# A change to a kernel

A Trainium2 kernel in raw Bass. Each change is traced through the code before it is run; then its result is given, and at the end why.

## The inputs

From the reference program:

~~~python
kernel_name = 'mk_prb_d1_jaxref_r8_3b51a7'
_drawn_inputs = setup_inputs
def setup_inputs(seed: int=0):
    np.random.seed(seed)
    _w = jnp.asarray
    def _L0_attn_setup():
        import jax, jax.numpy as jnp
        import numpy as np
        B, S, D, H = (2, 256, 256, 16)
        HD = D // H
        key = jax.random.key(seed)
        ks = jax.random.split(key, 5)
        scale = 0.02
        return {'hidden_states': jax.random.normal(ks[0], (B, S, D), dtype=jnp.float32), 'Wqkv_w': jax.random.normal(ks[1], (3 * D, D), dtype=jnp.float32) * scale, 'Wqkv_b': jax.random.normal(ks[2], (3 * D,), dtype=jnp.float32) * scale, 'out_w': jax.random.normal(ks[3], (D, D), dtype=jnp.float32) * scale, 'out_b': jax.random.normal(ks[4], (D,), dtype=jnp.float32) * scale}
    _L0_attn_in = _L0_attn_setup()
    def _L0_ffn_setup():
        import jax, jax.numpy as jnp
        import numpy as np
        CAP_FACTOR = 1.25
        MIN_CAPACITY = 4
        def _capacity(num_tokens, num_experts):
            cap = int(np.floor(CAP_FACTOR * num_tokens / num_experts))
            cap += cap % 2
            return max(cap, MIN_CAPACITY)
        key = jax.random.key(seed)
        k1, k2, k3, k4 = jax.random.split(key, 4)
        B, S, H, I, E = (4, 256, 256, 1024, 8)
        inputs = jax.random.normal(k1, (B, S, H), dtype=jnp.float32)
        gate_weight = jax.random.normal(k2, (E, H), dtype=jnp.float32) * np.sqrt(0.1 / H)
        wi = jax.random.normal(k3, (E, H, I), dtype=jnp.float32) * np.sqrt(0.1 / H)
        wo = jax.random.normal(k4, (E, I, H), dtype=jnp.float32) * np.sqrt(0.1 / I)
        return {'inputs': inputs, 'gate_weight': gate_weight, 'wi': wi, 'wo': wo}
    _L0_ffn_in = _L0_ffn_setup()
    _d = {'L0_attn_hidden_states': _L0_attn_in['hidden_states'], 'L0_attn_Wqkv_w': _L0_attn_in['Wqkv_w'], 'L0_attn_Wqkv_b': _L0_attn_in['Wqkv_b'], 'L0_attn_out_w': _L0_attn_in['out_w'], 'L0_attn_out_b': _L0_attn_in['out_b'], 'L0_ffn_gate_weight': _L0_ffn_in['gate_weight'], 'L0_ffn_wi': _L0_ffn_in['wi'], 'L0_ffn_wo': _L0_ffn_in['wo']}
    _x0 = _d['L0_attn_hidden_states']
    _d['L0_attn_hidden_states'] = jax.random.normal(jax.random.fold_in(jax.random.key(seed), 1), (4, 512, 256), dtype=_x0.dtype)
    del _x0
    return _d
def setup_inputs(seed=0):
    import zlib
    import numpy as np
    out = dict(_drawn_inputs(seed))
    spreads = {}
    factors = {'L0_attn_Wqkv_w': 8.0,
     'L0_attn_Wqkv_b': 7.451,
     'L0_attn_out_w': 5.837,
     'L0_attn_out_b': 12.34,
     'L0_ffn_gate_weight': 5.624,
     'L0_ffn_wi': 5.288,
     'L0_ffn_wo': 5.146}
    for name, (base, spread) in spreads.items():
        noise = np.random.default_rng([zlib.crc32(name.encode()), seed]).standard_normal(out[name].shape)
        drawn = base * np.exp(spread * noise) if base else spread * noise
        out[name] = jnp.asarray(drawn.astype(out[name].dtype))
    for name, factor in factors.items():
        out[name] = (out[name] * factor).astype(out[name].dtype)
    return out
~~~

## The kernel

This version passes the check below. Parts that the changes do not touch are left out, as marked.

~~~python
from contextlib import ExitStack
import concourse.bass as bass
from concourse import mybir
F32 = mybir.dt.float32
F32R = mybir.dt.float32r
BF16 = mybir.dt.bfloat16
I32 = mybir.dt.int32
ALU = mybir.AluOpType
ACT = mybir.ActivationFunctionType
AX_X = mybir.AxisListType.X
P = 128
Q_TERMS = (0, 0, 1, 1, 0, 2)
K_TERMS = (0, 1, 0, 1, 2, 0)
def before(index, limit):
    return index < limit if isinstance(index, int) else True
def after(index, limit):
    return index > limit if isinstance(index, int) else True
def transformer_block(nc, x_in, wqkv_in, bqkv_in, wo_in, bo_in, gate_in, wi_in, wout_in, out):
    B, S, D = x_in.shape
    T = B * S
    NT = T // P
    TB = S // P
    KT = D // P
    H = 16
    HD = D // H
    E, _, FF = wi_in.shape
    CAP = int(1.25 * T / E)
    CAP += CAP % 2
    FT = FF // P
    HALF = FT // 2
    SLOTS = E * CAP
    EPS = 1e-5
    SCALE = float(HD) ** -0.5
    NTERM = len(Q_TERMS)
    MAX_ROW = NTERM * HD
    ROWS = MAX_ROW + 2
    HG = 4
    GROUPS = B * H // HG
    PAIRS = GROUPS // 2
    GPB = H // HG
    ROW_TILES = [(r, min(P, CAP - r)) for r in range(0, CAP, P)]
    VG = D + E
    QK_TILES = 2 * KT
    RING = 3
    XT_BANKS = (0, 4)
    STACK = H * S
    assert S == 4 * P and D == 2 * P and FT == 8 and len(ROW_TILES) == 3 and GPB == 4 and HG * HD * 2 == P
    ctx = ExitStack()
    with ctx:
        def sem(name):
            return ctx.enter_context(nc.semaphore(name))
        base = (nc.sbuf_base + 31) // 32 * 32
        ARENA = 206 * 1024
        ctx.enter_context(nc.sbuf_tensor("arena", [P, ARENA // 4], F32))
        cursor = [0]
        def place(name, shape, dtype, at=None):
            size = 2 if dtype == BF16 else 4
            for n in shape[1:]:
                size *= n
            size = (size + 31) // 32 * 32
            offset = cursor[0] if at is None else at
            tensor = nc.alloc_sbuf_tensor_at(name, shape, dtype, offset=base + offset)
            if at is None:
                cursor[0] += size
                assert cursor[0] <= ARENA, (name, cursor[0])
            return tensor, offset + size
        def new(name, shape, dtype):
            return place(name, shape, dtype)[0]
# ... lines 69 to 74 left out
        stack = new("stack", [P, 4 * STACK], BF16)
        xT_h, at = place("xT_h", [P, B, KT, S], F32R, r_stack)
        xT_l, at = place("xT_l", [P, B, KT, S], F32R, at)
        r_second = r_stack + 4 * STACK
        wi_h, at = place("wi_h", [P, KT, FF], F32R, r_second)
        wi_l, at = place("wi_l", [P, KT, FF], F32R, at)
        wo_h, at = place("wo_h", [P, FT, D], F32R, at)
        wo_l, at = place("wo_l", [P, FT, D], F32R, at)
        assert at == r_second + 4 * STACK
        r_probs = cursor[0]
        gh, at = place("gh", [P, FT, CAP], F32R, r_probs)
        gl, at = place("gl", [P, FT, CAP], F32R, at)
        qkr, at = place("qkr", [P, 2, S], F32, at)
        parts, at = place("parts", [P, RING, 3, S], BF16, at)
# ... lines 89 to 96 left out
        poT, at = place("poT", [P, 2, S], F32, r_weights)
        ctx_sb, at = place("ctx_sb", [P, TB, P], F32, at)
        ctxT_h, at = place("ctxT_h", [P, S], F32R, at)
        ctxT_l, at = place("ctxT_l", [P, S], F32R, at)
        vslot, at = place("vslot", [P, 2, TB, HG, 32], F32, at)
        mrow, at = place("mrow", [32, 2, P], BF16, at)
        negm, at = place("negm", [P, 2, HG * TB], F32, at)
        mpart, at = place("mpart", [P, 2, 2, HG * TB], BF16, at)
        rsum, at = place("rsum", [P, 2, TB, HG], F32, at)
        assert at <= cursor[0]
        raw_wi = new("raw_wi", [P, KT, FF], F32)
        raw_wo = new("raw_wo", [P, FT, D], F32)
        zeros = place("zeros", [P, D], F32, cursor[0])[0]
# ... lines 110 to 117 left out
        t_a, at = place("t_a", [P, NT, E], F32, r_yT)
        t_b, at = place("t_b", [P, NT, E], F32, at)
        t_c, at = place("t_c", [P, NT, E], F32, at)
# ... lines 121 to 123 left out
        bvb, at = place("bvb", [P, KT, P], F32, r_rows)
        bvb_h, at = place("bvb_h", [P, KT, P], F32R, at)
        bvb_l, at = place("bvb_l", [P, KT, P], F32R, at)
        assert at <= cursor[0]
        ident = new("ident", [P, P], F32)
        identb = new("identb", [P, P], BF16)
        earlier = new("earlier", [P, P], BF16)
        onesb = new("onesb", [P, P], BF16)
# ... lines 132 to 158 left out
        ps = ctx.enter_context(nc.psum_tensor("ps", [P, 8, 512], F32))
        parts_d = nc.dram_tensor("parts_scratch", [B, 2, 3, D, S], BF16).ap()
        xd_d = nc.dram_tensor("slots_scratch", [SLOTS + T, D], F32).ap()
        yd_d = nc.dram_tensor("expert_rows_scratch", [SLOTS, D], F32).ap()
# ... lines 163 to 176 left out
        d_parts = [sem(f"d_parts{n}") for n in range(RING)]
# ... lines 178 to 182 left out
        d_xd, s_xdT, s_xdh, s_xdl = sem("d_xd"), sem("s_xdT"), sem("s_xdh"), sem("s_xdl")
        s_h, s_gelu, s_gh, s_gl = sem("s_h"), sem("s_gelu"), sem("s_gh"), sem("s_gl")
        s_y, s_yT, s_yb, s_yr, d_y = sem("s_y"), sem("s_yT"), sem("s_yb"), sem("s_yr"), sem("d_y")
        d_gather, s_wy, s_comb = sem("d_gather"), sem("s_wy"), sem("s_comb")
        d_stack = sem("d_stack")
        s_vz, s_vslot = sem("s_vz"), sem("s_vslot")
        s_smax, s_red, s_mhi, s_msplit = sem("s_smax"), sem("s_red"), sem("s_mhi"), sem("s_msplit")
        s_mT, s_mev = sem("s_mT"), sem("s_mev")
# ... lines 191 to 195 left out
        def piece(k, wi_t, wo_t):
            half = k % 2
            if k < 2:
                return wi_t[:, :, half * HALF * P:(half + 1) * HALF * P]
            return wo_t[:, half * HALF:(half + 1) * HALF, :]
# ... lines 201 to 204 left out
        N_QK = B * QK_TILES
        def stack_at(pair, is_k):
            p4 = pair % 4
            return p4 * 2 * HG * S + (p4 // 2) * STACK + (STACK if is_k else 0)
        def wait_used(eng, k, e):
            if k < 2:
                eng.wait_ge(s_h, FT * e + HALF * (k + 1))
            else:
                eng.wait_ge(s_yhalf if k == 2 else s_y, e + 1)
        LOADS_W, LOADS_SMALL = 4, 1
        STACK_LOADS = 2 * NTERM + 1
        block = ctx.enter_context(nc.Block())
        @block.sync
        def _(sp):
            for b in range(B):
                sp.dma_start(acc[:, b * TB:(b + 1) * TB, :], x_tiles[b]).then_inc(d_x[b], 16)
            def load_piece(k, e):
                if after(e, 0):
                    sp.wait_ge(w_lo[k], e)
                if k < 2:
                    src = wi_flat[:, bass.ds(e * KT, KT), (k % 2) * HALF * P:(k % 2 + 1) * HALF * P]
                else:
                    src = wout_flat[:, bass.ds(e * FT + (k % 2) * HALF, HALF), :]
                sp.dma_start(piece(k, raw_wi, raw_wo), src).then_inc(d_raw[k], 16)
            def load_rows(e):
                sp.wait_ge(s_xdT, e)
                sp.dma_start(xd[:, 0:2, :], xd_d[bass.ds(e * CAP, 2 * P), :].rearrange("(t p) d -> p t d", p=P)
                             ).then_inc(d_xd, 16)
                sp.dma_start(xd[0:CAP - 2 * P, 2, :], xd_d[bass.ds(e * CAP + 2 * P, CAP - 2 * P), :]).then_inc(d_xd, 16)
            def store_rows(e):
                sp.wait_ge(s_yr, 2 * e + 2)
                sp.dma_start(yd_d[bass.ds(e * CAP, 2 * P), :].rearrange("(t p) d -> p t d", p=P), y_rows[:, 0:2, :]
                             ).then_inc(d_y, 16)
                sp.dma_start(yd_d[bass.ds(e * CAP + 2 * P, CAP - 2 * P), :], y_rows[0:CAP - 2 * P, 2, :]).then_inc(d_y, 16)
            sp.wait_ge(d_x[B - 1], 16)
            for k in (0, 1, 2, 3):
                load_piece(k, 0)
            for n in range(N_QK):
                b, m = divmod(n, QK_TILES)
                sp.wait_ge(s_lo, n + 1)
                dst = parts_d[b, m // KT].rearrange("c (m p) s -> p c m s", p=P)[:, :, m % KT, :]
                sp.dma_start(dst, parts[:, n % RING, :, :]).then_inc(d_parts[n % RING], 16)
            load_piece(0, 1)
            load_piece(1, 1)
            load_rows(1)
            def expert(e):
                if before(e, E - 2):
                    load_rows(e + 2)
                if after(e, 0):
                    store_rows(e - 1)
                if before(e, E - 1):
                    load_piece(2, e + 1)
                    load_piece(3, e + 1)
                if before(e, E - 2):
                    load_piece(0, e + 2)
                    load_piece(1, e + 2)
            expert(0)
            with sp.Fori(1, E - 2) as e:
                expert(e)
            expert(E - 2)
            def load_stack(b):
                for which, terms in enumerate((Q_TERMS, K_TERMS)):
                    for r, part in enumerate(terms):
                        at = (b % 2) * 2 * STACK + which * STACK
                        dst = stack[r * HD:(r + 1) * HD, at:at + STACK].rearrange("p (h s) -> p h s", s=S)
                        src = parts_d[b, which, part].rearrange("(h d) s -> d h s", d=HD)
                        sp.dma_start(dst, src).then_inc(d_stack, 16)
                at = (b % 2) * 2 * STACK + STACK
                sp.dma_start(stack[MAX_ROW:ROWS, at:at + STACK].rearrange("r (n c) -> r n c", c=P),
                             onesb[0:2, :].unsqueeze(1).to_broadcast([2, STACK // P, P])).then_inc(d_stack, 16)
            for n in range(RING):
                sp.wait_ge(d_parts[n], 16 * ((N_QK - n + RING - 1) // RING))
            load_stack(0)
            expert(E - 1)
            store_rows(E - 1)
            wait_used(sp, 3, E - 1)
            sp.wait_ge(d_stack, 16 * STACK_LOADS)
            load_stack(1)
            def load_max(g, hg):
                sp.wait_ge(s_mev, g + 1)
                at = (g // GPB % 2) * 2 * STACK + hg * HG * S
                for r in range(2):
                    dst = stack[MAX_ROW + r:MAX_ROW + r + 1, at:at + HG * S].rearrange("r (c t) -> r c t", t=P)
                    sp.dma_start(dst, mrow[16 * r:16 * r + 16, g % 2, :]).then_inc(d_mrow[g % 2], 16)
            load_max(0, 0)
            for b in range(B):
                for hg in range(GPB):
# ... lines 292 to 294 left out
                    if hg == 3 and b + 2 < B:
                        sp.wait_ge(s_exp, 16 * GPB * (b + 1) + 2)
                        sp.wait_ge(d_stack, 16 * STACK_LOADS * (b + 2))
                        load_stack(b + 2)
                    if hg == 2 and b > 0:
                        sp.wait_ge(s_acc, GPB * b + 2)
                        sp.dma_start(out_tiles[b - 1], acc[:, (b - 1) * TB:b * TB, :]).then_inc(d_out, 16)
            sp.wait_ge(s_acc, GPB * B + 2)
# ... lines 303 to 341 left out
            def split_low(k, e):
                pool.wait_ge(w_hi[k], e + 1)
                pool.tensor_tensor(piece(k, wi_l, wo_l), piece(k, raw_wi, raw_wo), piece(k, wi_h, wo_h).bitcast(F32),
                                   ALU.subtract).then_inc(w_lo[k], 1)
# ... lines 346 to 349 left out
            def expert(e):
                split_low(3, e)
                if before(e, E - 1):
                    split_low(2, e + 1)
# ... lines 354 to 366 left out
            def copy_v(pair, u):
                g = 2 * pair + u
                if after(g, 1):
                    pool.wait_ge(s_pv, TB * g - TB)
                src = vg[:, bass.ds(pair // 2 * TB, TB), bass.ds(pair % 2 * 2 * HG * HD + u * HG * HD, HG * HD)]
                pool.tensor_copy(vslot[:, u, :, :, 0:HD], src.rearrange("p t (j c) -> p t j c", j=HG)
                                 ).then_inc(s_vslot, 1)
# ... lines 374 to 394 left out
        def _(act):
# ... lines 396 to 400 left out
            def weight_banks():
                for kt in range(KT):
                    yield wT_h[:, kt, 0:512], ps[:, 2 + kt, :]
                for kt in range(KT):
                    yield wT_h[:, kt, 512:512 + VG], ps[:, 4 + kt, 0:VG]
                yield woT_h[:], ps[:, 6, :].rearrange("p (k d) -> p k d", k=KT)
                yield b_cols[:], ps[:, 7, 0:3 * KT]
            def root(b):
                act.wait_ge(s_var, b + 1)
                act.activation(vare[:, b, :], vare[:, b, :], ACT.Sqrt).then_inc(s_root, 1)
# ... lines 411 to 415 left out
            def split_high(k, e):
                act.wait_ge(d_raw[k], 16 * e + 16)
                if after(e, 0):
                    wait_used(act, k, e - 1)
                act.activation(piece(k, wi_h, wo_h), piece(k, raw_wi, raw_wo), ACT.Copy).then_inc(w_hi[k], 1)
# ... lines 421 to 431 left out
            def middle_part(n):
                act.wait_ge(s_r, n + 1)
                act.activation(parts[:, n % RING, 1, :], qkr[:, n % 2, :], ACT.Copy).then_inc(s_mid, 1)
            for n in range(N_QK):
                act.wait_ge(s_qk, n + 1)
                if n >= 2:
                    act.wait_ge(s_r, n - 1)
                if n % 2:
                    if n >= RING:
                        act.wait_ge(d_parts[n % RING], 16 * (n // RING))
                    act.activation(parts[:, n % RING, 0, :], ps[:, 4 + n % 2, :], ACT.Identity,
                                   bias=b_cols[:, n % QK_TILES:n % QK_TILES + 1]).then_inc(s_hi_odd, 1)
# ... lines 444 to 449 left out
            middle_part(N_QK - 1)
            def rows_high(e):
                act.wait_ge(s_xdT, e + 1)
                if after(e, 0):
                    wait_used(act, 1, e - 1)
                act.activation(xdT_h[:], ps[:, 4:6, 0:CAP], ACT.Copy).then_inc(s_xdh, 1)
            def gelu(e, i):
                n = FT * e + i
                act.wait_ge(s_h, n + 1)
                if after(n, 1):
                    act.wait_ge(s_gl, n - 1)
                act.activation(g32[:, i % 2, :], ps[:, i % 2, 0:CAP], ACT.Gelu).then_inc(s_gelu, 1)
            def expert(e):
                for i in range(FT):
                    gelu(e, i)
                    if i == 1:
                        split_high(3, e)
                    if i == 5 and before(e, E - 1):
                        split_high(0, e + 1)
                if before(e, E - 1):
                    split_high(1, e + 1)
                    rows_high(e + 1)
                    split_high(2, e + 1)
                act.wait_ge(s_y, e + 1)
                if after(e, 0):
                    act.wait_ge(s_yb, e)
                act.activation(yT[:], ps[:, 2:4, 0:CAP], ACT.Copy).then_inc(s_yT, 1)
            rows_high(0)
            expert(0)
            with act.Fori(1, E - 1) as e:
                expert(e)
            expert(E - 1)
            def turn_max(g, u):
                act.wait_ge(s_mT, g + 1)
                act.activation(mrow[:, u, :], ps[0:32, 7, 0:P // 2].bitcast(BF16), ACT.Copy).then_inc(s_mev, 1)
            def take_out(g, u):
                act.wait_ge(s_pv, TB * g + TB)
                if after(g, 1):
                    act.wait_ge(s_pt, g - 1)
                act.activation(poT[:, u, :], ps[:, 6, :], ACT.Copy).then_inc(s_po, 1)
            def context_high(q):
                act.wait_ge(s_cT, q + 1)
                act.activation(ctxT_h[:], ps[:, 7, :], ACT.Copy).then_inc(s_cTh, 1)
            def group(p, u):
                g = 2 * p + u
                for st in range(TB):
                    if after(g, 0):
                        act.wait_ge(s_pv, TB * g + st + 1 - TB)
                    for j in range(HG):
                        n = 16 * g + HG * st + j
                        act.wait_ge(s_st, n + 1)
                        act.activation(probs[:, st, j, :], ps[:, 4 + j % 2, :], ACT.Exp, scale=SCALE
                                       ).then_inc(s_exp, 1)
                    if st == 0 and after(g, 0):
                        take_out(g - 1, 1 - u)
                    if st == 1 and (u == 0 or before(p, PAIRS - 1)):
                        turn_max(g + 1, 1 - u)
                if u == 0 and after(p, 0):
                    context_high(p - 1)
            act.sem_inc(s_exp, 2)
            act.wait_ge(s_vz, 2)
            turn_max(0, 0)
            act.wait_ge(s_gl, FT * E)
            wait_used(act, 3, E - 1)
            group(0, 0)
            group(0, 1)
            with act.Fori(1, PAIRS - 1) as p:
                group(p, 0)
# ... lines 518 to 523 left out
        def _(dve):
            ln, route = [0], [0]
            def chain(counter, semaphore, instruction):
                instruction.then_inc(semaphore, 1)
                counter[0] += 1
                dve.wait_ge(semaphore, counter[0])
            def statistics(b):
                dve.wait_ge(d_x[b], 16)
                for t in range(TB):
                    last = dve.bn_stats(stats[:, t, :], acc[:, b * TB + t, :])
                chain(ln, s_ln, last)
                for t in range(TB):
                    last = dve.bn_aggr(mv[:, b, t, :], stats[:, t, :])
                chain(ln, s_ln, last)
                dve.tensor_scalar(vare[:, b, :], mv[:, b, :, 1], EPS, None, ALU.add).then_inc(s_var, 1)
            def normalise_tokens(b):
                dve.wait_ge(s_root, b + 1)
                chain(ln, s_ln, dve.reciprocal(rstd[:, b, :], vare[:, b, :]))
                for t in range(TB):
                    last = dve.tensor_scalar(xn[:, b * TB + t, :], acc[:, b * TB + t, :], mv[:, b, t, 0:1],
                                             rstd[:, b, t:t + 1], ALU.subtract, ALU.mult)
                last.then_inc(s_xn, 1)
            def weight_banks():
                for kt in range(KT):
                    yield wT_l[:, kt, 0:512], ps[:, 2 + kt, :], wT_h[:, kt, 0:512]
                for kt in range(KT):
                    yield wT_l[:, kt, 512:512 + VG], ps[:, 4 + kt, 0:VG], wT_h[:, kt, 512:512 + VG]
                yield woT_l[:], ps[:, 6, :].rearrange("p (k d) -> p k d", k=KT), woT_h[:]
# ... lines 552 to 576 left out
            def per_tile(column):
                return column[:].unsqueeze(2).to_broadcast([P, NT, E])
            def per_expert(row):
                return row[:, :].unsqueeze(1).to_broadcast([P, NT, E])
# ... lines 581 to 601 left out
            def weights_of_tokens():
                chain(route, s_route, dve.tensor_scalar(keep[:], c_b[:], float(CAP), None, ALU.is_lt))
                dve.tensor_tensor(from_slot[:], c_c[:], keep[:], ALU.mult).then_inc(s_index, 1)
                dve.wait_ge(s_exp8, 1)
                chain(route, s_route, dve.tensor_reduce(c_a[:], t_b[:], AX_X, ALU.add))
                chain(route, s_route, dve.reciprocal(weight[:], c_a[:]))
                dve.tensor_tensor(weight[:], weight[:], keep[:], ALU.mult).then_inc(s_index, 1)
            def split_low(k, e):
                dve.wait_ge(w_hi[k], e + 1)
                dve.tensor_tensor(piece(k, wi_l, wo_l), piece(k, raw_wi, raw_wo), piece(k, wi_h, wo_h).bitcast(F32),
                                  ALU.subtract).then_inc(w_lo[k], 1)
            def low_part(n):
                dve.wait_ge(s_mid, n + 1)
                dve.tensor_tensor(parts[:, n % RING, 2, :], qkr[:, n % 2, :], parts[:, n % RING, 1, :], ALU.subtract
                                  ).then_inc(s_lo, 1)
            for n in range(N_QK):
                dve.wait_ge(s_qkf, n + 1)
                if n % 2 == 0:
                    if n >= RING:
                        dve.wait_ge(d_parts[n % RING], 16 * (n // RING))
                    dve.tensor_copy(parts[:, n % RING, 0, :], qkf[:, n % 2, :]).then_inc(s_hi_even, 1)
                dve.wait_ge(s_hi_odd if n % 2 else s_hi_even, n // 2 + 1)
                if n >= 2:
                    dve.wait_ge(s_lo, n - 1)
                dve.tensor_tensor(qkr[:, n % 2, :], qkf[:, n % 2, :], parts[:, n % RING, 0, :], ALU.subtract
                                  ).then_inc(s_r, 1)
                if n:
                    low_part(n - 1)
                if n in (12, 14):
                    split_low(n // 2 - 6, 0)
            low_part(N_QK - 1)
            weights_of_tokens()
            def rows_low(e):
                dve.wait_ge(s_xdh, e + 1)
                dve.tensor_tensor(xdT_l[:], ps[:, 4:6, 0:CAP], xdT_h[:].bitcast(F32), ALU.subtract
                                  ).then_inc(s_xdl, 1)
            def rows_back(e):
                dve.wait_ge(s_yb, e + 1)
                if after(e, 0):
                    dve.wait_ge(d_y, 32 * e)
                dve.tensor_copy(y_rows[:, 0:2, :], ps[:, 6, :].rearrange("p (t d) -> p t d", d=D)).then_inc(s_yr, 1)
                dve.tensor_copy(y_rows[0:CAP - 2 * P, 2, :], ps[0:CAP - 2 * P, 7, 0:D]).then_inc(s_yr, 1)
            def expert(e):
                for i in range(FT):
                    n = FT * e + i
                    dve.wait_ge(s_gelu, n + 1)
                    if i % HALF == 0 and after(e, 0):
                        wait_used(dve, 2 + i // HALF, e - 1)
                    dve.tensor_copy(gh[:, i, :], g32[:, i % 2, :]).then_inc(s_gh, 1)
                    dve.wait_ge(s_gh, n + 1)
                    dve.tensor_tensor(gl[:, i, :], g32[:, i % 2, :], gh[:, i, :].bitcast(F32), ALU.subtract
                                      ).then_inc(s_gl, 1)
                    if i == 3 and after(e, 0):
                        rows_back(e - 1)
                    if i == 6 and before(e, E - 1):
                        split_low(0, e + 1)
                if before(e, E - 1):
                    split_low(1, e + 1)
                    rows_low(e + 1)
            rows_low(0)
            expert(0)
            with dve.Fori(1, E - 1) as e:
                expert(e)
            expert(E - 1)
            rows_back(E - 1)
            dve.sem_inc(s_acc, 2)
            def reduce_max(g, u, c):
                dve.wait_ge(s_smax, 8 * g + c + 1)
                col = c // 2 * TB + c % 2 * 2
                dve.tensor_reduce(negm[:, u, col:col + 2], ps[:, 2 * (c % 2):2 * (c % 2) + 2, :], AX_X, ALU.max,
                                  negate=True).then_inc(s_red, 1)
            def split_max(g, u):
                dve.wait_ge(s_red, 8 * g + 8)
                if after(g, 1):
                    dve.wait_ge(s_mT, g - 1)
                dve.tensor_copy(mpart[:, u, 0, :], negm[:, u, :]).then_inc(s_mhi, 1)
                dve.wait_ge(s_mhi, g + 1)
                dve.tensor_tensor(mpart[:, u, 1, :], negm[:, u, :], mpart[:, u, 0, :], ALU.subtract
                                  ).then_inc(s_msplit, 1)
            def normalise(g, u):
                dve.wait_ge(s_pt, g + 1)
                rows = ps[:, 7, :].rearrange("p (i j c) -> p i j c", i=TB, j=HG)
                dve.reciprocal(rsum[:, u], rows[:, :, :, HD]).then_inc(s_rs, 1)
                dve.wait_ge(s_rs, g + 1)
                dst = ctx_sb[:, :, u * HG * HD:(u + 1) * HG * HD].rearrange("p i (j c) -> p i j c", j=HG)
                dve.tensor_tensor(dst, rows[:, :, :, 0:HD], rsum[:, u].unsqueeze(3).to_broadcast([P, TB, HG, HD]),
                                  ALU.mult).then_inc(s_ctx, 1)
            def context_low(q):
                dve.wait_ge(s_cTh, q + 1)
                dve.tensor_tensor(ctxT_l[:], ps[:, 7, :], ctxT_h[:].bitcast(F32), ALU.subtract).then_inc(s_cTl, 1)
            def accumulate(q, half):
                dve.wait_ge(s_op, 2 * q + half + 1)
                tiles = acc[:, bass.ds(q // 2 * TB + 2 * half, 2), :]
                dve.tensor_tensor(tiles, ps[:, 7, :].rearrange("p (i d) -> p i d", i=2), tiles, ALU.add
                                  ).then_inc(s_acc, 1)
            def group(p, u):
                g = 2 * p + u
                more = before(p, PAIRS - 1)
                for st in range(TB):
                    if more:
                        reduce_max(g + 2, u, 2 * st)
                        reduce_max(g + 2, u, 2 * st + 1)
                    if st == 0 and u == 1 and after(p, 0):
                        accumulate(p - 1, 0)
                    if st == 2 and after(g, 0):
                        normalise(g - 1, 1 - u)
                if more:
                    split_max(g + 2, u)
                if u == 0 and after(p, 0):
                    context_low(p - 1)
                if u == 1 and after(p, 0):
                    accumulate(p - 1, 1)
            for g in range(2):
                for c in range(8):
                    reduce_max(g, g, c)
                split_max(g, g)
            group(0, 0)
            group(0, 1)
            dve.wait_ge(s_comb, B)
            with dve.Fori(1, PAIRS - 1) as p:
                group(p, 0)
                group(p, 1)
# ... lines 724 to 730 left out
        def _(pe):
            pe.wait_ge(s_const, 4)
            pe.wait_ge(d_w, 16 * LOADS_W)
            def turn(dst, src, identity):
                return pe.transpose(dst, src, identity)
            def product(dst, w_parts, x_parts, first, last):
                (wh, wl), (xh, xl) = w_parts, x_parts
                pe.matmul(dst, wh, xh, start=first, stop=False)
                pe.matmul(dst, wl, xh, start=False, stop=False)
                return pe.matmul(dst, wh, xl, start=False, stop=last)
# ... lines 741 to 755 left out
            def turn_tokens(b):
                pe.wait_ge(s_xn, b + 1)
                if b >= 2:
                    pe.wait_ge(s_xTl, b - 1)
                for kt in range(KT):
                    for t in range(TB):
                        last = turn(ps[:, XT_BANKS[b % 2] + kt, t * P:(t + 1) * P], xn[:, b * TB + t, kt * P:(kt + 1) * P], ident[:])
                last.then_inc(s_xT, 1)
# ... lines 764 to 785 left out
            def count():
                pe.wait_ge(s_oneh, 1)
                pe.matmul(ps[:, 6, 256:256 + P], hot, onesb[:], start=True, stop=True).then_inc(s_count, 1)
            def rank():
                pe.wait_ge(s_countb, 1)
                pe.wait_ge(s_mask, 5)
                pe.matmul(ps[:, 6, 0:NT * E], earlier[:], hot, start=True, stop=False)
                pe.matmul(ps[:, 6, 0:NT * E], countsb[:], tiles_before[:], start=False, stop=True).then_inc(s_rank, 1)
            for n in range(N_QK):
                b, m = divmod(n, QK_TILES)
# ... lines 796 to 802 left out
                    pe.wait_ge(s_xTl, B)
                for kt in range(KT):
                    col = slice(m * P, (m + 1) * P)
                    last = product(ps[:, 4 + n % 2, :], (wT_h[:, kt, col], wT_l[:, kt, col]),
                                   (xT_h[:, b, kt, :], xT_l[:, b, kt, :]), kt == 0, kt == KT - 1)
                last.then_inc(s_qk, 1)
            def turn_rows(e):
                if after(e, 0):
                    pe.wait_ge(d_xd, 32 * e)
                else:
                    pe.wait_ge(d_xd0, 32)
                if after(e, 0):
                    pe.wait_ge(s_xdl, e)
                for kt in range(KT):
                    for r, (at, rows) in enumerate(ROW_TILES):
                        last = turn(ps[:, 4 + kt, at:at + rows], xd[0:rows, r, kt * P:(kt + 1) * P], ident[0:rows, 0:rows])
                last.then_inc(s_xdT, 1)
            def turn_back(e):
                pe.wait_ge(s_yT, e + 1)
                if after(e, 0):
                    pe.wait_ge(s_yr, 2 * e)
                for r, (at, rows) in enumerate(ROW_TILES):
                    for kt in range(KT):
                        to = r % 2 * D + kt * P
                        last = turn(ps[0:rows, 6 + r // 2, to:to + P], yT[:, kt, at:at + rows], ident[:])
                last.then_inc(s_yb, 1)
            def expert(e):
                for i in range(FT):
                    n = FT * e + i
                    if i % HALF == 0:
                        pe.wait_ge(w_lo[i // HALF], e + 1)
                    if i == 0:
                        pe.wait_ge(s_xdl, e + 1)
                    if after(n, 1):
                        pe.wait_ge(s_gelu, n - 1)
                    for kt in range(KT):
                        col = slice(i * P, (i + 1) * P)
                        last = product(ps[:, i % 2, 0:CAP], (wi_h[:, kt, col], wi_l[:, kt, col]),
                                       (xdT_h[:, kt, :], xdT_l[:, kt, :]), kt == 0, kt == KT - 1)
                    last.then_inc(s_h, 1)
                    if i == 2 and after(e, 0):
                        turn_back(e - 1)
                    if i == 5 and before(e, E - 1):
                        turn_rows(e + 1)
                if after(e, 0):
                    pe.wait_ge(s_yT, e)
                for i in range(FT):
                    if i % HALF == 0:
                        pe.wait_ge(w_lo[2 + i // HALF], e + 1)
                    pe.wait_ge(s_gl, FT * e + i + 1)
                    for m in range(KT):
                        col = slice(m * P, (m + 1) * P)
                        last = product(ps[:, 2 + m, 0:CAP], (wo_h[:, i, col], wo_l[:, i, col]),
                                       (gh[:, i, :], gl[:, i, :]), i == 0, i == FT - 1)
                    if i == HALF - 1:
                        last.then_inc(s_yhalf, 1)
                last.then_inc(s_y, 1)
            pe.wait_ge(s_qkf, N_QK)
            pe.wait_ge(s_vg, NT)
            turn_rows(0)
            expert(0)
            with pe.Fori(1, E - 1) as e:
                expert(e)
            expert(E - 1)
            turn_back(E - 1)
            pe.wait_ge(s_gelu, FT * E)
            pe.wait_ge(s_yT, E)
            pe.wait_ge(s_xdl, E)
            pe.wait_ge(s_yr, 2 * E)
            woT_hf, woT_lf = (m[:].rearrange("p k d -> p (k d)") for m in (woT_h, woT_l))
            def max_scores(p, u, c):
                n = 8 * (2 * p + u) + c
                if after(n, 1):
                    pe.wait_ge(s_red, n - 1)
                at = (u * HG + c // 2) * S
                for i in range(2):
                    col = at + (c % 2 * 2 + i) * P
                    last = pe.matmul(ps[:, 2 * (c % 2) + i, :], stack[0:MAX_ROW, bass.ds(stack_at(p, False) + col, P)],
                                     stack[0:MAX_ROW, bass.ds(stack_at(p, True) + at, S)], start=True, stop=True)
                last.then_inc(s_smax, 1)
            def turn_max(g, u):
                pe.wait_ge(s_msplit, g + 1)
                turn(ps[0:2 * HG * TB, 7, 0:P // 2].bitcast(BF16), mpart[:, u].rearrange("p r c -> p (r c)"), identb[:]
                     ).then_inc(s_mT, 1)
            def scores(p, u, st, j):
                n = 16 * (2 * p + u) + HG * st + j
                pe.wait_ge(s_exp, n + 1)
                at = (u * HG + j) * S
                pe.matmul(ps[:, 4 + j % 2, :], stack[0:ROWS, bass.ds(stack_at(p, True) + at + st * P, P)],
                          stack[0:ROWS, bass.ds(stack_at(p, False) + at, S)], start=True, stop=True).then_inc(s_st, 1)
            def weigh(g, u, st):
                pe.wait_ge(s_exp, 16 * g + HG * st + HG + 2)
                if st == 0:
                    pe.wait_ge(s_vslot, g + 1)
                    if after(g, 0):
                        pe.wait_ge(s_po, g)
                for j in range(HG):
                    last = pe.matmul(ps[32 * j:32 * j + 32, 6, :], vslot[:, u, st, j, :], probs[:, st, j, :],
                                     start=(st == 0), stop=(st == TB - 1))
                last.then_inc(s_pv, 1)
            def turn_out(g, u):
                pe.wait_ge(s_po, g + 1)
                for i in range(TB):
                    last = turn(ps[:, 7, i * P:(i + 1) * P], poT[:, u, i * P:(i + 1) * P], ident[:])
                last.then_inc(s_pt, 1)
            def turn_context(q):
                pe.wait_ge(s_ctx, 2 * q + 2)
                for i in range(TB):
                    last = turn(ps[:, 7, i * P:(i + 1) * P], ctx_sb[:, i, :], ident[:])
                last.then_inc(s_cT, 1)
            def project(q, half):
                rows = bass.ds(q % 2 * D, D)
                for i in range(2):
                    col = slice((2 * half + i) * P, (2 * half + i + 1) * P)
                    last = product(ps[:, 7, i * D:(i + 1) * D], (ctxT_h[:, col], ctxT_l[:, col]),
                                   (woT_hf[:, rows], woT_lf[:, rows]), True, True)
                last.then_inc(s_op, 1)
            def group(p, u):
                g = 2 * p + u
                more = before(p, PAIRS - 1)
                if more and u == 0:
                    pe.wait_ge(d_stack, 16 * STACK_LOADS * ((p + 1) // 2 + 1))
                pe.wait_ge(d_mrow[u], 32 * p + 32)
                for st in range(TB):
                    for j in range(HG):
                        scores(p, u, st, j)
                        if j % 2 and more:
                            max_scores(p + 1, u, 2 * st + j // 2)
                        if j == 1:
                            if st:
                                weigh(g, u, st - 1)
                            elif after(g, 0):
                                weigh(g - 1, 1 - u, TB - 1)
                    if st == 0 and u == 1 and after(p, 0):
                        pe.wait_ge(s_cTh, p)
                        pe.wait_ge(s_cTl, p)
                        project(p - 1, 0)
                    if st == 1 and (u == 0 or more):
                        pe.wait_ge(s_mev, g + 1)
                        if after(g, 1):
                            pe.wait_ge(s_ctx, g - 1)
                        if after(p, 0):
                            pe.wait_ge(s_acc, 2 * p + u)
                        turn_max(g + 1, 1 - u)
                    if st == 2 and after(g, 0):
                        if u == 0 or more:
                            pe.wait_ge(s_mev, g + 2)
                        else:
                            pe.wait_ge(s_acc, 2 * p + 1)
                        turn_out(g - 1, 1 - u)
                    if st == 3 and u == 0 and after(p, 0):
                        turn_context(p - 1)
                    if st == 3 and u == 1 and after(p, 0):
                        pe.wait_ge(s_ctx, g)
                        project(p - 1, 1)
            pe.wait_ge(d_stack, 16 * STACK_LOADS)
            for u in range(2):
                for c in range(8):
                    max_scores(0, u, c)
                    if u == 1 and c == 3:
                        turn_max(0, 0)
            group(0, 0)
            group(0, 1)
            with pe.Fori(1, PAIRS - 1) as p:
                group(p, 0)
                group(p, 1)
            group(PAIRS - 1, 0)
# ... lines 970 to 979 left out
_INS = ["L0_attn_hidden_states", "L0_attn_Wqkv_w", "L0_attn_Wqkv_b", "L0_attn_out_w", "L0_attn_out_b",
        "L0_ffn_gate_weight", "L0_ffn_wi", "L0_ffn_wo"]
def kernel(**inputs):
# ... lines 983 to 988 left out
    for name in _INS:
        a = _np.ascontiguousarray(inputs[name])
        arrays[f"in_{name}"] = a
        args.append(nc.dram_tensor(f"in_{name}", a.shape, _mybir.dt.from_np(a.dtype), kind="ExternalInput").ap())
    shape = arrays["in_" + _INS[0]].shape
    args.append(nc.dram_tensor("out_0", shape, _mybir.dt.float32, kind="ExternalOutput").ap())
# ... lines 995 to 998 left out
~~~

## The check

Each version is built for the chip and then run in the instruction-level simulator with its race detector on. The run must end, and the outputs must be finite and agree with the reference within bounds. A version can fail by a data race, a semaphore race, a deadlock, NaN or inf, wrong values, a read of memory that it has not written, or a refusal by the build. The simulator fills memory that was never written with NaN and refuses most reads of bytes that still belong to an earlier tile.

## Change 1, to the kernel above

~~~diff
--- before.py
+++ after.py
@@ -100,6 +100,7 @@
         ctxT_l, at = place("ctxT_l", [P, S], F32R, at)
         vslot, at = place("vslot", [P, 2, TB, HG, 32], F32, at)
         mrow, at = place("mrow", [32, 2, P], BF16, at)
+        negm_row = place("negm_row", [P, 2 * HG * TB], F32, at)[0]
         negm, at = place("negm", [P, 2, HG * TB], F32, at)
         mpart, at = place("mpart", [P, 2, 2, HG * TB], BF16, at)
         rsum, at = place("rsum", [P, 2, TB, HG], F32, at)
@@ -236,6 +237,16 @@
                 sp.dma_start(yd_d[bass.ds(e * CAP, 2 * P), :].rearrange("(t p) d -> p t d", p=P), y_rows[:, 0:2, :]
                              ).then_inc(d_y, 16)
                 sp.dma_start(yd_d[bass.ds(e * CAP + 2 * P, CAP - 2 * P), :], y_rows[0:CAP - 2 * P, 2, :]).then_inc(d_y, 16)
+            def load_stack(b):
+                for which, terms in enumerate((Q_TERMS, K_TERMS)):
+                    for r, part in enumerate(terms):
+                        at = (b % 2) * 2 * STACK + which * STACK
+                        dst = stack[r * HD:(r + 1) * HD, at:at + STACK].rearrange("p (h s) -> p h s", s=S)
+                        src = parts_d[b, which, part].rearrange("(h d) s -> d h s", d=HD)
+                        sp.dma_start(dst, src).then_inc(d_stack, 16)
+                at = (b % 2) * 2 * STACK + STACK
+                sp.dma_start(stack[MAX_ROW:ROWS, at:at + STACK].rearrange("r (n c) -> r n c", c=P),
+                             onesb[0:2, :].unsqueeze(1).to_broadcast([2, STACK // P, P])).then_inc(d_stack, 16)
             sp.wait_ge(d_x[B - 1], 16)
             for k in (0, 1, 2, 3):
                 load_piece(k, 0)
@@ -247,6 +258,9 @@
             load_piece(0, 1)
             load_piece(1, 1)
             load_rows(1)
+            for n in range(RING):
+                sp.wait_ge(d_parts[n], 16 * ((N_QK - n + RING - 1) // RING))
+            load_stack(0)
             def expert(e):
                 if before(e, E - 2):
                     load_rows(e + 2)
@@ -262,19 +276,6 @@
             with sp.Fori(1, E - 2) as e:
                 expert(e)
             expert(E - 2)
-            def load_stack(b):
-                for which, terms in enumerate((Q_TERMS, K_TERMS)):
-                    for r, part in enumerate(terms):
-                        at = (b % 2) * 2 * STACK + which * STACK
-                        dst = stack[r * HD:(r + 1) * HD, at:at + STACK].rearrange("p (h s) -> p h s", s=S)
-                        src = parts_d[b, which, part].rearrange("(h d) s -> d h s", d=HD)
-                        sp.dma_start(dst, src).then_inc(d_stack, 16)
-                at = (b % 2) * 2 * STACK + STACK
-                sp.dma_start(stack[MAX_ROW:ROWS, at:at + STACK].rearrange("r (n c) -> r n c", c=P),
-                             onesb[0:2, :].unsqueeze(1).to_broadcast([2, STACK // P, P])).then_inc(d_stack, 16)
-            for n in range(RING):
-                sp.wait_ge(d_parts[n], 16 * ((N_QK - n + RING - 1) // RING))
-            load_stack(0)
             expert(E - 1)
             store_rows(E - 1)
             wait_used(sp, 3, E - 1)
@@ -631,6 +632,23 @@
                     split_low(n // 2 - 6, 0)
             low_part(N_QK - 1)
             weights_of_tokens()
+            def reduce_max(g, u, c):
+                dve.wait_ge(s_smax, 8 * g + c + 1)
+                col = c // 2 * TB + c % 2 * 2
+                dve.tensor_reduce(negm[:, u, col:col + 2], ps[:, 2 * (c % 2):2 * (c % 2) + 2, :], AX_X, ALU.max,
+                                  negate=True).then_inc(s_red, 1)
+            def split_max(g, u):
+                dve.wait_ge(s_red, 8 * g + 8)
+                if after(g, 1):
+                    dve.wait_ge(s_mT, g - 1)
+                dve.tensor_copy(mpart[:, u, 0, :], negm[:, u, :]).then_inc(s_mhi, 1)
+                dve.wait_ge(s_mhi, g + 1)
+                dve.tensor_tensor(mpart[:, u, 1, :], negm[:, u, :], mpart[:, u, 0, :], ALU.subtract
+                                  ).then_inc(s_msplit, 1)
+            def first_max(e, half):
+                dve.wait_ge(s_smax, 2 * e + half + 1)
+                dve.tensor_reduce(negm_row[:, bass.ds(e * TB + 2 * half, 2)], ps[:, 4:6, :], AX_X, ALU.max, negate=True
+                                  ).then_inc(s_red, 1)
             def rows_low(e):
                 dve.wait_ge(s_xdh, e + 1)
                 dve.tensor_tensor(xdT_l[:], ps[:, 4:6, 0:CAP], xdT_h[:].bitcast(F32), ALU.subtract
@@ -651,6 +669,8 @@
                     dve.wait_ge(s_gh, n + 1)
                     dve.tensor_tensor(gl[:, i, :], g32[:, i % 2, :], gh[:, i, :].bitcast(F32), ALU.subtract
                                       ).then_inc(s_gl, 1)
+                    if i in (1, 4):
+                        first_max(e, i // 4)
                     if i == 3 and after(e, 0):
                         rows_back(e - 1)
                     if i == 6 and before(e, E - 1):
@@ -662,22 +682,10 @@
             expert(0)
             with dve.Fori(1, E - 1) as e:
                 expert(e)
+            split_max(0, 0)
             expert(E - 1)
             rows_back(E - 1)
             dve.sem_inc(s_acc, 2)
-            def reduce_max(g, u, c):
-                dve.wait_ge(s_smax, 8 * g + c + 1)
-                col = c // 2 * TB + c % 2 * 2
-                dve.tensor_reduce(negm[:, u, col:col + 2], ps[:, 2 * (c % 2):2 * (c % 2) + 2, :], AX_X, ALU.max,
-                                  negate=True).then_inc(s_red, 1)
-            def split_max(g, u):
-                dve.wait_ge(s_red, 8 * g + 8)
-                if after(g, 1):
-                    dve.wait_ge(s_mT, g - 1)
-                dve.tensor_copy(mpart[:, u, 0, :], negm[:, u, :]).then_inc(s_mhi, 1)
-                dve.wait_ge(s_mhi, g + 1)
-                dve.tensor_tensor(mpart[:, u, 1, :], negm[:, u, :], mpart[:, u, 0, :], ALU.subtract
-                                  ).then_inc(s_msplit, 1)
             def normalise(g, u):
                 dve.wait_ge(s_pt, g + 1)
                 rows = ps[:, 7, :].rearrange("p (i j c) -> p i j c", i=TB, j=HG)
@@ -711,10 +719,7 @@
                     context_low(p - 1)
                 if u == 1 and after(p, 0):
                     accumulate(p - 1, 1)
-            for g in range(2):
-                for c in range(8):
-                    reduce_max(g, g, c)
-                split_max(g, g)
+            split_max(1, 1)
             group(0, 0)
             group(0, 1)
             dve.wait_ge(s_comb, B)
@@ -806,13 +811,24 @@
                     last = product(ps[:, 4 + n % 2, :], (wT_h[:, kt, col], wT_l[:, kt, col]),
                                    (xT_h[:, b, kt, :], xT_l[:, b, kt, :]), kt == 0, kt == KT - 1)
                 last.then_inc(s_qk, 1)
+            def turn_max(g, u):
+                pe.wait_ge(s_msplit, g + 1)
+                turn(ps[0:2 * HG * TB, 7, 0:P // 2].bitcast(BF16), mpart[:, u].rearrange("p r c -> p (r c)"), identb[:]
+                     ).then_inc(s_mT, 1)
+            def first_max(e, half):
+                if after(e, 0) or half:
+                    pe.wait_ge(s_red, 2 * e + half)
+                for i in range(2):
+                    last = pe.matmul(ps[:, 4 + i, :], stack[0:MAX_ROW, bass.ds(e * S + (2 * half + i) * P, P)],
+                                     stack[0:MAX_ROW, bass.ds(e * S + STACK, S)], start=True, stop=True)
+                last.then_inc(s_smax, 1)
             def turn_rows(e):
                 if after(e, 0):
                     pe.wait_ge(d_xd, 32 * e)
                 else:
                     pe.wait_ge(d_xd0, 32)
                 if after(e, 0):
-                    pe.wait_ge(s_xdl, e)
+                    pe.wait_ge(s_red, 2 * e)
                 for kt in range(KT):
                     for r, (at, rows) in enumerate(ROW_TILES):
                         last = turn(ps[:, 4 + kt, at:at + rows], xd[0:rows, r, kt * P:(kt + 1) * P], ident[0:rows, 0:rows])
@@ -840,6 +856,13 @@
                         last = product(ps[:, i % 2, 0:CAP], (wi_h[:, kt, col], wi_l[:, kt, col]),
                                        (xdT_h[:, kt, :], xdT_l[:, kt, :]), kt == 0, kt == KT - 1)
                     last.then_inc(s_h, 1)
+                    if i in (1, 3):
+                        if not after(e, 0):
+                            pe.wait_ge(d_stack, 16 * STACK_LOADS)
+                        first_max(e, i // 3)
+                    if i == 6 and not before(e, E - 1):
+                        pe.wait_ge(s_yr, 2 * E - 2)
+                        turn_max(0, 0)
                     if i == 2 and after(e, 0):
                         turn_back(e - 1)
                     if i == 5 and before(e, E - 1):
@@ -867,7 +890,7 @@
             turn_back(E - 1)
             pe.wait_ge(s_gelu, FT * E)
             pe.wait_ge(s_yT, E)
-            pe.wait_ge(s_xdl, E)
+            pe.wait_ge(s_red, 2 * E)
             pe.wait_ge(s_yr, 2 * E)
             woT_hf, woT_lf = (m[:].rearrange("p k d -> p (k d)") for m in (woT_h, woT_l))
             def max_scores(p, u, c):
@@ -880,10 +903,6 @@
                     last = pe.matmul(ps[:, 2 * (c % 2) + i, :], stack[0:MAX_ROW, bass.ds(stack_at(p, False) + col, P)],
                                      stack[0:MAX_ROW, bass.ds(stack_at(p, True) + at, S)], start=True, stop=True)
                 last.then_inc(s_smax, 1)
-            def turn_max(g, u):
-                pe.wait_ge(s_msplit, g + 1)
-                turn(ps[0:2 * HG * TB, 7, 0:P // 2].bitcast(BF16), mpart[:, u].rearrange("p r c -> p (r c)"), identb[:]
-                     ).then_inc(s_mT, 1)
             def scores(p, u, st, j):
                 n = 16 * (2 * p + u) + HG * st + j
                 pe.wait_ge(s_exp, n + 1)
@@ -955,12 +974,6 @@
                     if st == 3 and u == 1 and after(p, 0):
                         pe.wait_ge(s_ctx, g)
                         project(p - 1, 1)
-            pe.wait_ge(d_stack, 16 * STACK_LOADS)
-            for u in range(2):
-                for c in range(8):
-                    max_scores(0, u, c)
-                    if u == 1 and c == 3:
-                        turn_max(0, 0)
             group(0, 0)
             group(0, 1)
             with pe.Fori(1, PAIRS - 1) as p:
~~~

### Trace

1. The hunks, in order.
- Allocation: `negm_row` [P, 32] F32 at the offset of `negm`, with `at` not advanced.
- SP: `load_stack` defined earlier. The `d_parts` waits and `load_stack(0)` move from before `expert(E - 1)` to before `expert(0)`.
- DVE: `reduce_max` and `split_max` defined earlier, and new `first_max` (banks 4, 5, `s_smax`, `s_red`).
- DVE `expert`: `first_max` at i = 1 and i = 4.
- DVE: `split_max(0, 0)` before `expert(E - 1)`. The initial reduce loop is replaced by `split_max(1, 1)`.
- PE: `turn_max` defined earlier, new `first_max` (banks 4, 5), and the `turn_rows` wait becomes `s_red`.
- PE `expert`: `first_max` at i = 1 and 3, and `turn_max(0, 0)` (bank 7) at i = 6 of the last expert.
- PE tail: `s_xdl` wait becomes `s_red >= 2E`, and the initial `max_scores` loop with its `turn_max(0, 0)` goes.

2. Sizes. T = 2048, E = 8, CAP = 320, FT = 8, HALF = 4, TB = 4, HG = 4, and STACK = 8192 elements. `negm` is [P, 2, 16] F32, which is 128 bytes. `negm_row` has 32 columns, also 128 bytes, so the alias is exact. `first_max(e, half)` writes columns 4e + 2·half and the next one. The old code wrote `negm[:, u, c//2*4 + c%2*2]`. With e = 4u + c//2 and half = c%2 the flat column is the same: e = 0 gives 0..3, e = 4 gives 16..19 and e = 7 gives 28..31. No space is added.

3. Does an earlier `load_stack(0)` overwrite live data? For b = 0, `at` is 0 or STACK, so it writes the first 32768 bytes per partition of `stack`. These alias `xT_h` and `xT_l` (16384 bytes each). Expert weights start at `r_second = r_stack + 4 * STACK`, beyond that range. PE's readers of `xT` are the query/key products and, in lines partly left out, the value and gate products. SP runs `load_rows(1)` first, whose `sp.wait_ge(s_xdT, 1)` is met by `turn_rows(0)`, issued after `pe.wait_ge(s_vg, NT)` and `pe.wait_ge(s_qkf, N_QK)`. Both groups of products are therefore over. The `d_parts` waits ask for the full 16 per store on each ring slot, so the scratch data has landed. That closes it.

4. Does PE see the stack? In expert 0 at i = 1, `not after(0, 0)` is true, so PE waits for `d_stack >= 208`, with 13 loads of 16. SP needs `s_xdT >= 1`, `w_lo[0]`, `w_lo[1]` and the stores, all of which come without expert 0 reaching i = 1. There is no cycle. Later experts follow on the same PE queue. `load_stack(1)` still waits for 208 and for `wait_used(sp, 3, E - 1)` before touching the second half.

5. Banks 4 and 5, expert e. At i = 0 PE waits for `s_xdl >= e + 1`, so `rows_low(e)` has read them, and `rows_high(e)` finished before that through `s_xdh`.
- `first_max(e, 0)` waits for `s_red >= 2e` and raises `s_smax` to 2e + 1. DVE reduces at its i = 1 and raises `s_red` to 2e + 1.
- `first_max(e, 1)` at PE i = 3 waits for exactly 2e + 1. DVE reduces at i = 4, giving 2e + 2.
- `turn_rows(e + 1)` at i = 5 waits for `s_red >= 2(e + 1)`.

Middle trip e = 3: 6, 7, 8. Last trip e = 7: 14, 15, 16. Each write of 4 and 5 follows the preceding read. Each product is 512 fp32 wide, one full bank, with `start=True`. The 96-row operands start at partition 0, and the DVE input is one PSUM tensor, which is legal.

6. Could these waits deadlock? PE at i = 3 needs DVE past i = 1, which needs gelu 1, which needs the i = 1 product that PE has already issued. PE at i = 5 needs DVE past i = 4. DVE at i = 3 calls `rows_back(e - 1)`, which needs `s_yb >= e` from `turn_back(e - 1)` at PE i = 2. Gelu 4 needs the PE i = 4 product, already issued. No cycle forms.

7. Counts afterwards. Both `s_smax` and `s_red` stand at 16. `max_scores(1, 0, 0)` has n = 16 and waits for `s_red >= 15`; `reduce_max(2, 0, 0)` waits for `s_smax >= 17`. Banks 0..3 are guarded at the tail by `s_gelu` and `s_yT`, and banks 4 and 5 by `s_red >= 16`. `split_max(0, 0)` runs with `s_red` at 14 and needs 8, which covers experts 0..3. `split_max(1, 1)` needs 16. The numbering matches the old code.

8. The bytes of `negm` and `mpart` are now written during the experts, inside the region from `r_weights`. Which other tensors live there is in lines left out, so nothing is concluded about them.

9. Bank 7. In expert 7 at i = 6 PE waits for `s_yr >= 14`, which `rows_back(6)` gives at DVE i = 3. It then waits for `s_msplit >= 1`, already given. So `turn_max(0, 0)` may safely write `ps[0:32, 7, 0:64]` (fp32 words) and raise `s_mT` to 1. Who reads it, and when?

10. The reader is ACT: `act.activation(mrow[:, u, :], ps[0:32, 7, 0:P // 2].bitcast(BF16), ...)`. ACT has no hunk in the diff. Its `turn_max(0, 0)` still stands after `expert(E - 1)`, `act.sem_inc(s_exp, 2)` and `act.wait_ge(s_vz, 2)`. The last ACT instruction of that expert is the `yT` copy that raises `s_yT` to 8.

11. The next PE writer of bank 7 is `turn_back(7)`, issued straight after `expert(E - 1)`. Its waits are `s_yT >= 8` and `s_yr >= 14`. For r = 2, rows = 64 and `to` is 0 or 128, so it writes `ps[0:64, 7, 0:256]`. This covers all of `ps[0:32, 7, 0:64]`. Is any wait for `s_mev` before it? The first such wait is `pe.wait_ge(s_mev, g + 1)` in `group`, far later. Nor does ACT wait for `s_yb >= 8` or for `s_yr` before its read; `s_mT` was already 1 from i = 6.

12. Both sides are thus released by the same event: the `yT` copy lets PE start `turn_back(7)`, while ACT goes on to read bank 7. No semaphore orders ACT's read against PE's write, in either direction. Before the change `turn_max(0, 0)` came after `turn_back` and after `pe.wait_ge(s_yr, 2 * E)`, so `s_mT` put the ACT read behind both. The Trainium skill's PSUM page says a TensorE write and a ScalarE read in one bank and quadrant must be separated by a semaphore, and that colliding reads return wrong data. If PE wins, `mrow` also takes expert output instead of the negated maxima.

13. Remaining places: `turn_max(1, 1)` in group 0 waits for `s_mev >= 1`, and the bank 6 write of `turn_back(7)` has its reader guarded by `s_yb`. Neither adds a fault.

14. Forecast: the missing ordering in bank 7 between ACT's `turn_max(0, 0)` read and PE's `turn_back(E - 1)` write exists on every schedule. It should be reported as a data race before any wrong output is compared. No deadlock or build refusal precedes it in the printed lines.

Verdict before the run: it fails with a data race (chance of passing: 4 in 100).

### Result

The version read memory that it had not written, or went out of bounds.

~~~text
RuntimeError: Attempt to read data for sbuf tensor negm_77 (id: 35) accessed memory that's potentially conflicting with
  - negm_row_76 (line 62, 
~~~

## Trying a fix

The message, cut after `negm_row_76 (line 62,`, refuses a read of `negm_77`. The change places `negm_row` and `negm` as two tensors over the same 128 bytes. `first_max` writes through `negm_row`, and `split_max(0, 0)` reads through `negm` before `expert(E - 1)`, so its bytes still belong to the other tensor. `split_max(1, 1)` has the same slip. One allocation is needed; a flattened view of `negm` keeps columns 4e + 2·half and the traced numbering. Separately, steps 9 to 12 show that `turn_back(E - 1)` can overwrite bank 7 before ACT reads it. Moving PE's `turn_max(0, 0)` behind `pe.wait_ge(s_yr, 2 * E)` restores that order. A wait for `s_mev` before `turn_back` would instead rest on the left-out producer of `s_vz`.

~~~diff
--- before.py
+++ after.py
@@ -101,6 +101,6 @@
         vslot, at = place("vslot", [P, 2, TB, HG, 32], F32, at)
         mrow, at = place("mrow", [32, 2, P], BF16, at)
-        negm_row = place("negm_row", [P, 2 * HG * TB], F32, at)[0]
         negm, at = place("negm", [P, 2, HG * TB], F32, at)
+        negm_row = negm[:].rearrange("p u c -> p (u c)")
         mpart, at = place("mpart", [P, 2, 2, HG * TB], BF16, at)
         rsum, at = place("rsum", [P, 2, TB, HG], F32, at)
@@ -861,7 +861,4 @@
                             pe.wait_ge(d_stack, 16 * STACK_LOADS)
                         first_max(e, i // 3)
-                    if i == 6 and not before(e, E - 1):
-                        pe.wait_ge(s_yr, 2 * E - 2)
-                        turn_max(0, 0)
                     if i == 2 and after(e, 0):
                         turn_back(e - 1)
@@ -893,4 +890,5 @@
             pe.wait_ge(s_red, 2 * E)
             pe.wait_ge(s_yr, 2 * E)
+            turn_max(0, 0)
             woT_hf, woT_lf = (m[:].rearrange("p k d -> p (k d)") for m in (woT_h, woT_l))
             def max_scores(p, u, c):
~~~

The writes and reads now name one tensor, and a runtime slice of a flattened view already serves `woT_hf`. `s_mT` again puts ACT's bank 7 read after `turn_back(E - 1)` and its DVE reader; ACT still supplies `s_mev` before the next writer. The counts of `s_red`, `s_smax`, `s_mT` and space stay unchanged. The main risk is a left-out tensor over `negm` or `mpart`, now written during the experts, which the first error could have hidden. Chance of passing: 77 in 100.

The patched version passed the check.

The run confirms that the patched version passes; it was not run on a chip. The view of `negm` removes the refusal, which was the checker's alone. Moving `turn_max(0, 0)` cures the bank 7 ordering that the trace found, though no run reported that race or tested this hunk alone. It gives up the first turn of the maxima inside the last expert. The early reductions and `load_stack(0)` stay.

## Why change 1 failed

The deciding rule is the checker's, from the message and the check's text: bytes belong to the tensor last written there, and most reads under another name are refused. Before the change `reduce_max` wrote `negm` and `split_max` read it under the same name.

The reported fault is only the checker's objection: by the code, both layouts cover the same bytes, and `dve.wait_ge(s_red, 8 * g + 8)` orders the DVE read after its eight writes. Not run on a chip.

The trace in hindsight. Step 2 stopped short. Its arithmetic is right that "the alias is exact", but it treated equal addresses as enough. It never asked under which name the bytes are written before `negm[:, u, :]` reads them, though the check says that it "refuses most reads of bytes that still belong to an earlier tile". Step 7 met the read again in `split_max(0, 0)` and checked only the semaphore count.

Step 14 ranked wrongly as well. `split_max(0, 0)` stands before DVE's `expert(E - 1)`, while the bank 7 conflict lies after that expert's work, so the refusal is met first.

The bank 7 finding of steps 9 to 12 holds by the code in the direction that matters: nothing keeps `turn_back(E - 1)` from writing before ACT has read. Step 12's "in either direction" goes further than the printed lines, because ACT also waits for `s_vz`, whose producer is left out; if that wait put the read after the write, ACT would read expert output instead of racing. The failing run did not report the finding. The patched version removes it by issuing PE's `turn_max(0, 0)` after `pe.wait_ge(s_yr, 2 * E)`.

To carry over. When a change lays a second named tensor over existing bytes to get another view, check that each read uses the name under which those bytes were last written; equal addresses and a sound semaphore order do not satisfy this checker.
